# A change to a kernel

A Trainium2 kernel in raw Bass. Each change is traced through the code before it is run; then its result is given, and at the end why.

## The inputs

From the reference program:

~~~python
kernel_name = 'mk_flamingo_gated_d4_seqx_r4_3864b2'
~~~

The reference program's inputs, by name, type and shape:

~~~text
x: float32 [8, 256, 512]
ctx_2048: float32 [8, 256, 512]
g_xattn: float32 [4]
g_ffn: float32 [4]
L0_xattn_w: float32 [512]
L0_xattn_u: float32 [512]
L0_ffn_w_gate_up: float32 [2816, 512]
L0_ffn_w_down: float32 [512, 1408]
L0_ffn_norm_weight: float32 [512]
L1_xattn_Wq: float32 [512, 512]
L1_xattn_Wg: float32 [512, 512]
L1_xattn_bg: float32 [512]
L1_xattn_Wkv: float32 [1024, 512]
L1_xattn_Wo: float32 [512, 512]
L1_ffn_ln_gamma: float32 [512]
L1_ffn_ln_beta: float32 [512]
L1_ffn_spline_bases: float32 [64, 8, 16]
L1_ffn_spline_slopes: float32 [64, 8, 16]
L1_ffn_output_scale: float32 [64]
L2_xattn_time_decay: float32 [512]
L2_xattn_time_first: float32 [512]
L2_ffn_router_w: float32 [8, 512]
L2_ffn_down_w: float32 [8, 16, 512]
L2_ffn_up_w: float32 [8, 512, 16]
L3_xattn_decay: float32 []
L3_xattn_W_in: float32 [512, 512]
L3_xattn_b_in: float32 [512]
L3_xattn_W_out: float32 [512, 512]
L3_xattn_b_out: float32 [512]
L3_xattn_gamma: float32 [512]
L3_xattn_beta: float32 [512]
L3_ffn_Wq: float32 [512, 512]
L3_ffn_keys: float32 [4, 128, 2, 64]
L3_ffn_e_down: float32 [4096, 512]
L3_ffn_e_up: float32 [4096, 512]
~~~

## The kernel

This version passes the check below. Parts that the changes do not touch are left out, as marked.

~~~python
from contextlib import ExitStack
import concourse.bass as bass
from concourse import mybir
ALU = mybir.AluOpType
ACT = mybir.ActivationFunctionType
F32 = mybir.dt.float32
BF16 = mybir.dt.bfloat16
F32R = mybir.dt.float32r
U32 = mybir.dt.uint32
AX = mybir.AxisListType
P = 128
B, T, D = 8, 256, 512
N = B * T
NT = N // P
DC = D // P
TB = T // P
LN_EPS = 1e-5
# ... lines 18 to 21 left out
def here(i, h):
    return 2 * i + h + 3
def before(i, h):
    return 2 * i + h + 1
def both(i):
    return 2 * i + 4
class Phase:
# ... lines 29 to 31 left out
        self.sems, self.before = [], Phase.last
    def sb(self, name, shape, dt=F32):
        return self.ctx.enter_context(self.nc.sbuf_tensor(f"{self.name}_{name}", shape, dt))
    def ps(self, name, shape, dt=F32):
        return self.ctx.enter_context(self.nc.psum_tensor(f"{self.name}_{name}", shape, dt))
    def sem(self, name):
        s = self.held.enter_context(self.nc.semaphore(f"{self.name}_{name}"))
        self.sems.append(s)
        return s
    pair_sem = sem
# ... lines 42 to 48 left out
                def _(sp):
                    for s in self.sems:
                        sp.sem_clear(s)
# ... lines 52 to 59 left out
def count_from_two(eng, *sems):
    for s in sems:
        eng.sem_inc(s, 2)
def row_stats(dve, stats, m, var, w1, w2, step, at):
    dve.tensor_tensor(w1, stats[:, :, 1], stats[:, :, 4], ALU.add).then_inc(step, 1)
    dve.tensor_tensor(w2, stats[:, :, 1], stats[:, :, 4], ALU.subtract).then_inc(step, 1)
    dve.tensor_tensor(var, stats[:, :, 2], stats[:, :, 5], ALU.add).then_inc(step, 1)
    dve.wait_ge(step, at + 3)
    dve.tensor_scalar(m, w1, 0.5, None, ALU.mult).then_inc(step, 1)
    dve.scalar_tensor_tensor(w2, w2, 0.25, w2, ALU.mult, ALU.mult).then_inc(step, 1)
    dve.wait_ge(step, at + 5)
    dve.scalar_tensor_tensor(var, var, 1.0 / D, w2, ALU.mult, ALU.add).then_inc(step, 1)
    return at + 6
def rsqrt(dve, act_ask, act_said, asked, out, a, root, w, step, at):
    dve.wait_ge(step, at)
    dve.sem_inc(act_ask, 1)
    dve.wait_ge(act_said, asked)
    dve.reciprocal(out, root).then_inc(step, 1)
    dve.wait_ge(step, at + 1)
    dve.tensor_tensor(w, out, out, ALU.mult).then_inc(step, 1)
    dve.wait_ge(step, at + 2)
    dve.tensor_tensor(w, w, a, ALU.mult).then_inc(step, 1)
    dve.wait_ge(step, at + 3)
    dve.tensor_scalar(w, w, -0.5, 1.5, ALU.mult, ALU.add).then_inc(step, 1)
    dve.wait_ge(step, at + 4)
    dve.tensor_tensor(out, out, w, ALU.mult).then_inc(step, 1)
    return at + 5
# ... lines 87 to 97 left out
def wkv_phase(nc, R, A, name, gate, w_name, u_name, KV=None, rows_dram=None, raw=None):
    ph = Phase(nc, name)
    first = KV is not None
    X, ident, tg, stats = R["X"], R["ident"], R["tg"], R["stats"]
# ... lines 102 to 105 left out
    m, var, rstd, w1, w2, nm = (ph.sb(n, [P, NT]) for n in ("m", "var", "rstd", "w1", "w2", "nm"))
    root = w2 if first else ph.sb("root", [P, NT])
# ... lines 108 to 116 left out
    wu_in, v_in = ph.sem("wu_in"), [ph.sem(f"v_in{k}") for k in range(3)]
    step, var_ready, lnv_ready, rooted, nm_ready = (ph.sem(n) for n in ("step", "var", "lnv", "rooted", "nm"))
# ... lines 119 to 121 left out
    t_ready, m_ready, y_ready, yT_ready, x_ready = (ph.sem(n) for n in ("t", "mr", "y", "yT", "x"))
    own = not first
    if own:
        rowsum, part = ph.sb("rowsum", [P, NT]), ph.sb("part", [P, 1])
        dev = [ph.sb(f"dev{j}", [P, D], BF16) for j in range(TB)]
        part_made, mean_ready, dev_ready = ph.sem("part"), ph.sem("mean"), ph.sem("dev")
# ... lines 128 to 157 left out
    block = ph.start()
# ... lines 159 to 331 left out
    def _(act):
# ... lines 333 to 386 left out
        def deviate(b):
            act.wait_ge(mean_ready, b + 1)
            for j in range(TB):
# ... lines 390 to 392 left out
                act.activation(dev[j][:, :], X[:, t, :], ACT.Square, scale=-1.0, bias=stats[:, t, 1:2],
                               accum_out=stats[:, t, 2:3]).then_inc(dev_ready, 1)
# ... lines 395 to 494 left out
    def _(pool):
        if first:
# ... lines 497 to 499 left out
            pool.affine_select(out=ident[:, :], in_=ident[:, :], compare_op=ALU.not_equal, fill=1.0, base=0,
                               pattern=[[-1, P]], channel_multiplier=1).then_inc(zeroed, 1)
# ... lines 502 to 507 left out
        if own:
            pool.memset(part[:, :], 1.0 / D).then_inc(part_made, 1)
            pool.wait_ge(part_made, 1)
            for b in range(B if first else B - 1):
                pool.wait_ge(x_ready, TB * (b + 1))
                ts = slice(TB * b, TB * (b + 1))
# ... lines 514 to 516 left out
    def _(dve):
# ... lines 518 to 609 left out
        def add_to_x(b):
            for j in range(TB):
                t = TB * b + j
                dve.wait_ge(yT_ready, t + 1)
                dve.scalar_tensor_tensor(X[:, t, :], y_ps[j][:, :, :].rearrange("p c n -> p (c n)"),
                                         ntg[:, 0:1], X[:, t, :], ALU.mult, ALU.add).then_inc(x_ready, 1)
            for j in range(TB):
                t = TB * b + j
                dve.wait_ge(x_ready, t + 1)
                dve.bn_stats(stats[:, t, :], X[:, t, :])
# ... lines 620 to 682 left out
def ternary_phase(nc, R, A, wgu_q, holes, unit, wgu, wd, sums):
    ph = Phase(nc, "ternary")
    F = A["L0_ffn_w_downT"].shape[0]
    FC = F // P
    tot, scale = ph.sb("tot", [P, 2]), ph.sb("scale", [P, 2])
    s_ps = ph.ps("s_ps", [P, 35])
    added, step = ph.sem("added"), ph.sem("step")
    scaled, clipped, rounded, done, kept = (ph.sem(n) for n in ("scaled", "clipped", "rounded", "done", "kept"))
    block = ph.start()
# ... lines 692 to 697 left out
    def _(pe):
        ph.tidy(pe)
        pe.matmul(s_ps[:, :], lhsT=R["ones"][:, :], rhs=sums[:, :], start=True, stop=True).then_inc(added, 1)
    @block.scalar
    def _(act):
        act.wait_ge(step, 5)
        for w, _, k in parts[own:]:
            act.activation(w, w, ACT.Identity, scale=scale[:, k:k + 1], bias=R["magic"][:, 0:1]).then_inc(scaled, 1)
        for n, (w, q, _) in enumerate(parts[own:]):
            act.wait_ge(clipped, n + 1)
            if n == 2:
                act.wait_ge(done, 1)
            elif n:
                act.wait_ge(kept, 2 if n > 2 else 1)
            act.activation(q, w, ACT.Identity, bias=R["magic"][:, 1:2]).then_inc(done, 1)
# ... lines 713 to 745 left out
def bitnet_phase(nc, R, A, wgu_q, wd_q, unit, hq, Wh, Wl, Wr, bg, gate):
    ph = Phase(nc, "L0f")
    X, identb, tg, stats, magic = R["X"], R["identb"], R["tg"], R["stats"], R["magic"]
    F = wgu_q.shape[3]
# ... lines 750 to 752 left out
    m, var, r1, r2, root, w1, w2 = (ph.sb(n, [P, NT]) for n in ("m", "var", "r1", "r2", "root", "w1", "w2"))
# ... lines 754 to 765 left out
    nw_in, step, asked, rooted = ph.sem("nw_in"), ph.sem("step"), ph.sem("asked"), ph.sem("rooted")
# ... lines 767 to 770 left out
    gu_ready, rl_ready, sq_ready, hid_ready = (ph.pair_sem(n) for n in ("gu", "rl", "sq", "hid"))
    hm_ready, hc_ready, hr_ready, hs_ready, hk_ready, hq_ready = (ph.pair_sem(n) for n in ("hm", "hc", "hr", "hs", "hk", "hq"))
    h_turned, hqT_ready, o_ready, x_ready, st_ready = (ph.pair_sem(n) for n in ("h_turned", "hqT", "o", "x", "st"))
    block = ph.start()
# ... lines 775 to 785 left out
    def _(sp):
        sp.dma_start(nw[:, :], A["L0_ffn_norm_weight"].partition_broadcast(P)).then_inc(nw_in, 16)
        for k, n in enumerate(("L1_xattn_WqT", "L1_xattn_WgT", "L1_xattn_WoT")):
            sp.dma_start(Wr[:, k * DC:(k + 1) * DC, :], A[n].rearrange("(c p) n -> p c n", p=P)).then_inc(W_in, 16)
        sp.dma_start(bg[:, :], A["L1_xattn_bg"].rearrange("(c p) -> p c", p=P), allow_slow_non_contiguous=True).then_inc(W_in, 16)
        sp.wait_ge(W_in, 64)
        sp.wait_ge(Wl_ready, NT + 2)
# ... lines 793 to 889 left out
    def _(pool):
        count_from_two(pool, Wh_ready, Wl_ready, hq_ready)
        with pool.Fori(0, NT // 2) as i:
            for h in range(2):
                n = 2 * i + h
                pool.wait_ge(hk_ready, n + 3)
                pool.wait_ge(h_turned, n + 1)
                pool.tensor_tensor(hq[h][:, :], hid[h][:, :], magic[:, 1:2].to_broadcast([P, F]), ALU.add).then_inc(hq_ready, 1)
                pool.wait_ge(W_in, 64)
                pool.tensor_copy(Whs[:, bass.ds(n, 1), :], Wrs[:, bass.ds(n, 1), :]).then_inc(Wh_ready, 1)
                pool.wait_ge(Wh_ready, n + 3)
                pool.tensor_tensor(Wls[:, bass.ds(n, 1), :], Wrs[:, bass.ds(n, 1), :], Whs[:, bass.ds(n, 1), :].bitcast(F32),
                                   ALU.subtract).then_inc(Wl_ready, 1)
    @block.vector
    def _(dve):
# ... lines 905 to 930 left out
        def scale(n, h):
# ... lines 932 to 996 left out
def linear_attention_phase(nc, R, A, KV, Wh, Wl, bg, gate, room):
    ph = Phase(nc, "L1x")
    X, ident, tg, stats = R["X"], R["ident"], R["tg"], R["stats"]
# ... lines 1000 to 1004 left out
    m, var, rstd, root, w1, w2, nm = (ph.sb(n, [P, NT]) for n in ("m", "var", "rstd", "root", "w1", "w2", "nm"))
    nbg, eps = ph.sb("nbg", [P, DC]), ph.sb("eps", [P, 1])
# ... lines 1007 to 1016 left out
    step, lnv_ready, rooted, nm_ready, var_ready, cleared = (ph.sem(n) for n in ("step", "lnv", "rooted", "nm", "var", "cleared"))
# ... lines 1018 to 1021 left out
    agh_ready, agl_ready, o_ready, x_ready = (ph.sem(n) for n in ("agh", "agl", "o", "x"))
    block = ph.start()
# ... lines 1024 to 1027 left out
    def _(pool):
        for h in range(2):
            pool.memset(kv[h][:, :, :, :, :], 0.0).then_inc(cleared, 1)
        pool.wait_ge(cleared, 2)
        for u in range(NU):
            since(pool, nd_ready, DC * (u - 1))
            for b in range(2):
                g = slice((2 * u + b) * DC, (2 * u + b + 1) * DC)
                for n in range(P // HD):
                    d = slice(n * HD, (n + 1) * HD)
                    pool.tensor_copy(kv[u % 2][d, b, :, 0, d], KV[d, g, 0:HD])
                    last = pool.tensor_copy(kv[u % 2][d, b, :, 1, d], KV[d, g, HD:HD + 1].to_broadcast([HD, DC, HD]))
            last.then_inc(kv_ready, 1)
# ... lines 1041 to 1137 left out
    def _(dve):
# ... lines 1139 to 1165 left out
        def add_to_x(k):
            dve.wait_ge(o_ready, k + 1)
            dve.scalar_tensor_tensor(X[:, k, :], o_ps[k % 2][:, :], tg[:, gate:gate + 1], X[:, k, :], ALU.mult, ALU.add).then_inc(x_ready, 1)
# ... lines 1169 to 1215 left out
def linker(eng, sem, at=0):
    count = [at]
    def link(ins):
        count[0] += 1
        ins.then_inc(sem, 1)
        eng.wait_ge(sem, count[0])
        return count[0]
    return link
def spline_phase(nc, R, A, gate, mean):
    ph = Phase(nc, "L1f")
    X, ident, ones, tg, stats = R["X"], R["ident"], R["ones"], R["tg"], R["stats"]
    NTL, NCL, SL, GR = 64, 8, 8, 16
    NP = NT // 2
# ... lines 1229 to 1232 left out
    m, var, v0, r1, r2, root, w1, w2 = (ph.sb(n, [P, NT]) for n in ("m", "var", "v0", "r1", "r2", "root", "w1", "w2"))
# ... lines 1234 to 1254 left out
    step, chain, asked, rooted = ph.sem("step"), ph.sem("chain"), ph.sem("asked"), ph.sem("rooted")
    nm_ready, own_made, sigs_ready, xn_ready, x_turned, sgT_ready, scored = (
        ph.sem(n) for n in ("nm", "own", "sigs", "xn", "x_turned", "sgT", "scored"))
# ... lines 1258 to 1262 left out
    put_ready, x_ready, st_ready = ph.pair_sem("put"), ph.pair_sem("x"), ph.pair_sem("st")
# ... lines 1264 to 1268 left out
    c_in, w_in, b_in, d_in = [ph.sem(f"c_in{k}") for k in range(2)], ph.sem("w_in"), ph.sem("b_in"), ph.sem("d_in")
    kept, wsel_made, summed, copied, turned, turned_back, mixed, mixed_back, proj = (
        ph.sem(n) for n in ("kept", "wsel", "summed", "copied", "turned", "turned_back", "mixed", "mixed_back", "proj"))
    block = ph.start()
    @block.sync
    def _(sp):
        sp.dma_start(slopes[:, :, :], A["L1_ffn_spline_slopes"].rearrange("a b g -> (a b) g").rearrange("(c p) g -> p c g", p=P)).then_inc(sl_in, 16)
        sp.dma_start(gT[:, :], A["L1_ffn_ln_gamma"].rearrange("(c p) -> p c", p=P), allow_slow_non_contiguous=True).then_inc(row_in, 16)
        sp.dma_start(bT[:, :], A["L1_ffn_ln_beta"].rearrange("(c p) -> p c", p=P), allow_slow_non_contiguous=True).then_inc(row_in, 16)
        sp.dma_start(TAB[:, 0:SL * GR], A["L1_ffn_spline_bases"].rearrange("a b g -> a (b g)")).then_inc(tab_in, 16)
        sp.dma_start(TAB[:, SL * GR:2 * SL * GR], A["L1_ffn_spline_slopes"].rearrange("a b g -> a (b g)")).then_inc(tab_in, 16)
        sp.dma_start(TAB[:, SC:SC + 1], A["L1_ffn_output_scale"].unsqueeze(1)).then_inc(tab_in, 16)
        for k, n in enumerate(("L1_ffn_ln_gamma", "L1_ffn_ln_beta")):
            sp.dma_start(TAB[:, SC + 1 + k * SL:SC + 1 + (k + 1) * SL], A[n].rearrange("(a b) -> a b", b=SL)).then_inc(tab_in, 16)
        sp.dma_start(K[:, 0:1], A["L3_xattn_decay"].partition_broadcast(P)).then_inc(d_in, 16)
        sp.dma_start(bi[:, :], A["L3_xattn_b_in"].rearrange("(c p) -> p c", p=P), allow_slow_non_contiguous=True).then_inc(b_in, 16)
        for k in range(2):
            sp.dma_start(C[:, k * NT // 2:(k + 1) * NT // 2, :],
                         A["ctx"].rearrange("(t p) c -> p t c", p=P)[:, k * NT // 2:(k + 1) * NT // 2, :]).then_inc(c_in[k], 16)
        for w, n in ((Wi, "L3_xattn_W_inT"), (Wo, "L3_xattn_W_outT")):
            sp.dma_start(w[:, :, :], A[n].rearrange("(c p) n -> p c n", p=P)).then_inc(w_in, 16)
    @block.gpsimd
    def _(pool):
# ... lines 1292 to 1297 left out
        pool.affine_select(out=own[:, :, :], in_=own[:, :, :], compare_op=ALU.is_ge, fill=0.0, base=0,
                           pattern=[[P, DC], [-SL, NTL]], channel_multiplier=1).then_inc(own_made, 1)
        pool.wait_ge(own_made, 2)
        pool.affine_select(out=own[:, :, :], in_=own[:, :, :], compare_op=ALU.is_ge, fill=0.0, base=SL - 1,
                           pattern=[[-P, DC], [SL, NTL]], channel_multiplier=-1).then_inc(own_made, 1)
# ... lines 1303 to 1382 left out
    def _(act):
# ... lines 1384 to 1389 left out
        def signs(g, c):
# ... lines 1391 to 1393 left out
            act.activation(sgT[g % 2][:, c, :], t_ps[c % 2][:, :, :].rearrange("p t n -> p (t n)"), ACT.Sign,
                           scale=gT[:, c:c + 1], bias=bT[:, c:c + 1]).then_inc(sgT_ready, 1)
# ... lines 1396 to 1432 left out
    def _(dve):
# ... lines 1434 to 1436 left out
        dve.tensor_scalar(var[:, :], v0[:, :], LN_EPS, None, ALU.add).then_inc(step, 1)
        n = rsqrt(dve, asked, rooted, 1, r1[:, :], var[:, :], root[:, :], w1[:, :], step, n + 1)
        dve.wait_ge(step, n)
        link = linker(dve, chain)
# ... lines 1441 to 1449 left out
        dve.tensor_scalar(shift[:, :], shift[:, :], tg[:, gate:gate + 1], -1.0, ALU.mult, ALU.mult).then_inc(nm_ready, 1)
# ... lines 1451 to 1456 left out
        dve.tensor_tensor(sigs[:, :, :], own[:, :, :], ss[:, 0, :].unsqueeze(2).to_broadcast([P, DC, NTL]), ALU.mult).then_inc(sigs_ready, 1)
        dve.wait_ge(io_made, 3)
        H = NT // 2
        for k in range(2):
# ... lines 1461 to 1470 left out
            dve.tensor_tensor(OH[:, s, :], TS[:, s, :], KM[:, s].unsqueeze(2).to_broadcast([P, H, NTL]), ALU.is_equal).then_inc(oh_made, 1)
            dve.wait_ge(oh_made, k + 1)
            for i in range(k * NP // 2, (k + 1) * NP // 2):
                dve.wait_ge(xs_ready, before(i, 1))
                dve.tensor_tensor(sg[1][:, :].rearrange("p (b a) -> p a b", b=SL), XN[:, 2 * i + 1, :].rearrange("p (a b) -> p a b", b=SL),
                                  OH[:, 2 * i + 1, :].unsqueeze(2).to_broadcast([P, NTL, SL]), ALU.mult).then_inc(xm_dve, 1)
# ... lines 1477 to 1512 left out
        link(dve.tensor_tensor(U[:, :, :], XS[:, :, :], RNG[:, :, 1:2].to_broadcast([P, NT, SL]), ALU.add))
        link(dve.tensor_tensor(U[:, :, :], U[:, :, :], RG[:, :].unsqueeze(2).to_broadcast([P, NT, SL]), ALU.mult))
# ... lines 1515 to 1518 left out
        link(dve.tensor_tensor(GI[:, :, :], GI[:, :, :], Z[:, :, :], ALU.subtract))
        link(dve.tensor_tensor(U[:, :, :], U[:, :, :], GI[:, :, :], ALU.subtract))
        link(dve.tensor_tensor(KN[:, :, :], kio[:, :].unsqueeze(1).to_broadcast([P, NT * SL, GR]),
                               GI[:, :, :].rearrange("p t j -> p (t j)").unsqueeze(2).to_broadcast([P, NT * SL, GR]), ALU.is_equal))
# ... lines 1523 to 1527 left out
        link(dve.tensor_tensor(DL[:, :, :], DL[:, :, :], U[:, :, :], ALU.mult))
        link(dve.tensor_tensor(DL[:, :, :], DL[:, :, :], Z[:, :, :], ALU.add))
        link(dve.tensor_tensor(DL[:, :, :], DL[:, :, :], LUT[:, :, SC:SC + 1].to_broadcast([P, NT, SL]), ALU.mult))
        dve.tensor_scalar(DL[:, :, :], DL[:, :, :], tg[:, gate:gate + 1], None, ALU.mult).then_inc(dl_made, 1)
        dve.wait_ge(moved, NT)
        with dve.Fori(0, NP) as i:
            for h in range(2):
                t = 2 * i + h
                dve.wait_ge(put_ready, here(i, h))
                dve.tensor_tensor(X[:, t, :], X[:, t, :], sg[h][:, :], ALU.add).then_inc(x_ready, 1)
            for h in range(2):
                t = 2 * i + h
# ... lines 1540 to 1553 stand in the diff
    def two(n, shape):
        return [ph.sb(f"{n}{h}", shape) for h in range(2)]
    xn, xT, a, aT = two("xn", [P, D]), two("xT", [P, DC, P]), two("a", [P, EI]), two("aT", [P, P])
    t_ps = [ph.ps(f"t_ps{h}", [P, DC, P]) for h in range(2)]
    h_ps = [ph.ps(f"h_ps{h}", [P, EI + E]) for h in range(2)]
    a_ps = [ph.ps(f"a_ps{h}", [P, P]) for h in range(2)]
    o_ps = [ph.ps(f"o_ps{h}", [P, D]) for h in range(2)]
    w_in, step, chain, asked, rooted, iota_made = (ph.sem(n) for n in ("w_in", "step", "chain", "asked", "rooted", "iota"))
# ... lines 1562 to 1581 stand in the diff
                pe.wait_ge(xT_ready, before(i, h))
                for c in range(DC):
                    last = pe.transpose(t_ps[h][:, c, :], xn[h][:, c * P:(c + 1) * P], ident[:, :])
                last.then_inc(turned, 1)
        def down(i):
            for h in range(2):
                pe.wait_ge(xT_ready, here(i, h))
                pe.wait_ge(H_ready, before(i, h))
                pe.wait_ge(LG_ready, before(i, h))
                for c in range(DC):
                    last = pe.matmul(h_ps[h][:, :], lhsT=xT[h][:, c, :], rhs=W[:, c, :], start=(c == 0), stop=(c == DC - 1))
                last.then_inc(h_ready, 1)
        def turn_a(i):
            for h in range(2):
                pe.wait_ge(a_ready, here(i, h))
                pe.wait_ge(aT_ready, before(i, h))
                pe.transpose(a_ps[h][:, :], a[h][:, :], ident[:, :]).then_inc(a_turned, 1)
        def up_again(i):
            for h in range(2):
                pe.wait_ge(aT_ready, here(i, h))
# ... lines 1602 to 1607 stand in the diff
        down(NP - 1)
        turn_a(0)
        with pe.Fori(0, NP - 1) as i:
            up_again(i)
            turn_a(i + 1)
        up_again(NP - 1)
    @block.scalar
    def _(act):
        count_from_two(act, xT_ready, H_ready, LG_ready, aT_ready)
        act.wait_ge(asked, 1)
        act.activation(root[:, :], var[:, :], ACT.Sqrt).then_inc(rooted, 1)
        act.activation(w3[:, :], tg[:, 0:1], ACT.Silu)
        def copy_turned(i, h):
            act.wait_ge(turned, here(i, h))
            act.wait_ge(h_ready, before(i, h))
            act.activation(xT[h][:, :, :], t_ps[h][:, :, :], ACT.Copy).then_inc(xT_ready, 1)
        def keep_hidden(i, h):
            act.wait_ge(h_ready, here(i, h))
            act.activation(H[:, 2 * i + h, :], h_ps[h][:, 0:EI], ACT.Silu).then_inc(H_ready, 1)
            act.activation(LG[:, 2 * i + h, :], h_ps[h][:, EI:EI + E], ACT.Copy).then_inc(LG_ready, 1)
        for h in range(2):
            copy_turned(0, h)
        with act.Fori(0, NP - 1) as i:
# ... lines 1631 to 1637 left out
        with act.Fori(0, NP) as i:
            for h in range(2):
                act.wait_ge(a_turned, here(i, h))
                act.wait_ge(o_ready, before(i, h))
                act.activation(aT[h][:, :], a_ps[h][:, :], ACT.Copy).then_inc(aT_ready, 1)
    @block.vector
    def _(dve):
        count_from_two(dve, xn_ready, a_ready, x_ready, st_ready)
        n = row_stats(dve, stats, m[:, :], var[:, :], w1[:, :], w2[:, :], step, 0)
        dve.wait_ge(step, n)
        dve.tensor_scalar(var[:, :], var[:, :], LN_EPS, None, ALU.add).then_inc(step, 1)
        n = rsqrt(dve, asked, rooted, 1, rstd[:, :], var[:, :], root[:, :], w1[:, :], step, n + 1)
        dve.wait_ge(step, n)
        with dve.Fori(0, NP) as i:
            for h in range(2):
                t = 2 * i + h
# ... lines 1654 to 1661 stand in the diff
        link(dve.tensor_reduce(MX[:, :], LG[:, :, :], AX.X, ALU.add))
        link(dve.reciprocal(MX[:, :], MX[:, :]))
        link(dve.tensor_tensor(WT[:, :, :], LG[:, :, :], MX[:, :].unsqueeze(2).to_broadcast([P, NT, E]), ALU.mult))
        link(dve.tensor_copy(RM[:, :, :], WT[:, :, :]))
        dve.wait_ge(iota_made, 1)
        for k in range(2):
            link(dve.tensor_reduce(MX[:, :], RM[:, :, :], AX.X, ALU.max))
            link(dve.tensor_tensor(K1[:, :, :], RM[:, :, :], MX[:, :].unsqueeze(2).to_broadcast([P, NT, E]), ALU.is_equal))
            link(dve.tensor_tensor(K1[:, :, :], K1[:, :, :], FI[:, :].unsqueeze(1).to_broadcast([P, NT, E]), ALU.mult))
            link(dve.tensor_reduce(MX[:, :], K1[:, :, :], AX.X, ALU.max))
            link(dve.tensor_tensor(K1[:, :, :], K1[:, :, :], MX[:, :].unsqueeze(2).to_broadcast([P, NT, E]), ALU.is_equal))
            if k == 0:
# ... lines 1674 to 1679 left out
        def weigh(i):
            for h in range(2):
                t = 2 * i + h
                dve.wait_ge(a_turned, before(i, h))
                dve.tensor_tensor(a[h][:, :].rearrange("p (e k) -> p e k", k=I),
                                  H[:, bass.ds(t, 1), :].rearrange("p t (e k) -> p (t e) k", k=I),
                                  WT[:, bass.ds(t, 1), :].rearrange("p a b -> p (a b)").unsqueeze(2).to_broadcast([P, E, I]),
                                  ALU.mult).then_inc(a_ready, 1)
        def add_to_x(i):
            for h in range(2):
                t = 2 * i + h
                dve.wait_ge(o_ready, here(i, h))
                dve.scalar_tensor_tensor(X[:, t, :], o_ps[h][:, :], tg[:, gate:gate + 1], X[:, t, :], ALU.mult, ALU.add).then_inc(x_ready, 1)
            for h in range(2):
                t = 2 * i + h
                dve.wait_ge(x_ready, here(i, h))
                dve.bn_stats(stats[:, t, :], X[:, t, :]).then_inc(st_ready, 1)
        weigh(0)
        with dve.Fori(0, NP - 1) as i:
            weigh(i + 1)
# ... lines 1700 to 1810 stand in the diff
    X, ident, stats = R["X"], R["ident"], R["stats"]
    NP = NT // 2
    HD, NK, KB = 4, 128, 8
    S = HD * KB
    E1 = A["L3_ffn_e_down"].shape[0]
    NQ, TG = 3, NT - NG
    tg = R["tg"]
    xT = ph.sb("xT", [P, DC, N])
    m, var, rstd, root, w1, w2 = (ph.sb(n, [P, NT]) for n in ("m", "var", "rstd", "root", "w1", "w2"))
    nm = ph.sb("nm", [P, NT])
    def two(n, shape, dt=F32):
        return [ph.sb(f"{n}{h}", shape, dt) for h in range(2)]
# ... lines 1823 to 1825 left out
    I, FW, PK = ph.sb("I", [P, 2, 2, S]), ph.sb("FW", [P, NT, S]), ph.sb("PK", [P, NT, S])
# ... lines 1827 to 1831 left out
    t_ps = [ph.ps(f"t_ps{h}", [P, DC, P]) for h in range(2)]
    q_ps = [ph.ps(f"q_ps{h}", [P, HD, P]) for h in range(2)]
    s_ps = [ph.ps(f"s_ps{h}", [P, 2 * HD, NK]) for h in range(2)]
    nm_ready, zeroed, io_made = ph.sem("nm"), ph.sem("zeroed"), ph.sem("io")
    step, chain, asked, rooted, xT_out, found, masked, keys_kept = ph.sem("step"), ph.sem("chain"), ph.sem("asked"), ph.sem("rooted"), ph.sem("xT_out"), ph.sem("found"), ph.sem("masked"), ph.sem("keys_kept")
    xn_ready, turned, xT_ready, q_ready, qT_ready, s_ready, sims_ready = (ph.pair_sem(n) for n in ("xn", "turned", "xT", "q", "qT", "s", "sims"))
    best_ready, at_ready, sums_ready, fin_ready, pk_ready, kept = (ph.pair_sem(n) for n in ("best", "at", "sums", "fin", "pk", "kept"))
    block = ph.start()
    @block.sync
    def _(sp):
        for q in range(NQ):
            sp.wait_ge(xT_ready, 4 * q + 6)
            sp.dma_start(xT_dram[q], xT[:, :, q * 4 * P:(q + 1) * 4 * P]).then_inc(xT_out, 16)
        sp.wait_ge(xT_out, 16 * NQ)
    @block.gpsimd
    def _(pool):
        for k, v in enumerate((-(KB - 1) / 2, KB * MAGIC, -KB * MAGIC)):
            pool.memset(near[:, k:k + 1], v).then_inc(zeroed, 1)
        pool.wait_ge(zeroed, 3)
        pool.iota(kio[:, 0, :], pattern=[[KB, KB]], base=0, channel_multiplier=0, allow_small_or_imprecise_dtypes=True).then_inc(io_made, 1)
        pool.iota(kio[:, 1, :], pattern=[[1, KB]], base=0, channel_multiplier=0, allow_small_or_imprecise_dtypes=True).then_inc(io_made, 1)
        with pool.Fori(0, NP) as i:
            pool.wait_ge(kept, both(i))
            for k in range(3):
                pool.tensor_tensor(rank[:, 0, :, :], rank[:, 0 if k else 1, :, :],
                                   near[:, k:k + 1].unsqueeze(2).to_broadcast([P, 2, S]), ALU.add).then_inc(found, 1)
                pool.wait_ge(found, FS * i + k + 1)
            pool.tensor_tensor(rank[:, 1, :, :], rank[:, 1, :, :], rank[:, 0, :, :], ALU.subtract).then_inc(found, 1)
            for j in range(2):
                pool.wait_ge(masked, 2 * i + 1 + j)
                M4 = M2[:, j, :, :].rearrange("p (a s) k -> p a s k", s=KB)
                pool.tensor_tensor(M4, M4, I[:, j, :, :].rearrange("p t (n k) -> p (t n) k", k=KB).unsqueeze(2).to_broadcast([P, 2 * HD, KB, KB]),
                                   ALU.mult).then_inc(found, 1)
    @block.tensor
    def _(pe):
        count_from_two(pe, turned, q_ready, s_ready)
        ph.tidy(pe)
        def pair(i, *regroup):
            for h in range(2):
                pe.wait_ge(xn_ready, here(i, h))
                pe.wait_ge(xT_ready, before(i, h))
# ... lines 1873 to 1875 left out
            for h in range(2):
                pe.wait_ge(xT_ready, here(i, h))
                pe.wait_ge(qT_ready, before(i, h))
# ... lines 1879 to 1885 left out
            for h in range(2):
                pe.wait_ge(qT_ready, here(i, h))
                pe.wait_ge(sims_ready, before(i, h))
# ... lines 1889 to 1896 left out
    def _(act):
        count_from_two(act, xn_ready, xT_ready, qT_ready, sims_ready)
        act.wait_ge(asked, 1)
        act.activation(root[:, :], var[:, :], ACT.Sqrt).then_inc(rooted, 1)
        def normalise(t, h):
            act.activation(xn[h][:, :], X[:, t, :], ACT.Identity, bias=nm[:, bass.ds(t, 1)], scale=rstd[:, bass.ds(t, 1)]).then_inc(xn_ready, 1)
        def pair(i, more):
            for h in range(2):
                t = 2 * i + h
                act.wait_ge(turned, here(i, h))
                act.activation(xT[:, :, bass.ds(t * P, P)], t_ps[h][:, :, :], ACT.Copy).then_inc(xT_ready, 1)
# ... lines 1908 to 1910 left out
            for h in range(2):
                act.wait_ge(q_ready, here(i, h))
                act.wait_ge(s_ready, before(i, h))
# ... lines 1914 to 1989 left out
        link = linker(dve, chain)
# ... lines 1991 to 2005 left out
def retrieve_phase(nc, R, A, name, xT_dram, rows_dram, first, second, idx, wts, stat, gate, out):
    ph = Phase(nc, name)
    X, tg = R["X"], R["tg"]
    NQ, CH = 3, 512
    TG, S, SG, LAG, ND = NT - NG, 32, 8, 12, 5
# ... lines 2011 to 2013 left out
    NP = EB // 2
    GR = CH // 4 // EB
# ... lines 2016 to 2043 left out
    summed, y_ready, stored = ph.sem("summed"), ph.sem("y"), ph.sem("stored")
# ... lines 2045 to 2051 left out
    block = ph.start()
    @block.sync
    def _(sp):
        def load_down(n, h):
            sp.wait_ge(edl_ready, n + 1)
            sp.dma_start(ed[h][:, :, :], A["L3_ffn_e_down"][bass.ds(n % EB, 1)].rearrange("e p c k -> p (e c) k")).then_inc(ed_in[h], 16)
        def load_up(n, h):
            sp.wait_ge(eul_ready, n + 1)
            sp.dma_start(eu[h][:, :], A["L3_ffn_e_up"][bass.ds(n % EB, 1)].rearrange("e p c -> p (e c)")).then_inc(eu_in[h], 16)
        load_up(0, 0)
        load_down(0, 0)
        load_down(1, 1)
        load_up(1, 1)
        with sp.Fori(1, NQ * NP) as i:
            load_down(2 * i, 0)
            load_down(2 * i + 1, 1)
            load_up(2 * i, 0)
            load_up(2 * i + 1, 1)
# ... lines 2070 to 2162 left out
    def _(act):
# ... lines 2164 to 2185 left out
        def one_hot(n, h):
# ... lines 2187 to 2191 left out
            for g in range(GR):
                last = act.activation(oh1[h][:, g, :], oh1[h][:, g, :], ACT.Relu, scale=minus[:, n * GR + g:n * GR + g + 1],
                                      bias=first[:, 1, n * GR + g:n * GR + g + 1])
# ... lines 2195 to 2243 left out
    def _(dve):
# ... lines 2245 to 2263 left out
        def split_x(q):
            for c in range(DC):
                dve.wait_ge(xh_ready, DC * q + c + 1)
                dve.tensor_tensor(xl[:, c, :], xc[:, c, :], xh[:, c, :].bitcast(F32), ALU.subtract).then_inc(xl_ready, 1)
        def down_low(n, h):
            dve.wait_ge(edh_ready, n + 3)
            dve.tensor_tensor(edl[h][:, :, :], ed[h][:, :, :], edh[h][:, :, :].bitcast(F32), ALU.subtract).then_inc(edl_ready, 1)
        def up_low(n, h):
            dve.wait_ge(euh_ready, n + 3)
            dve.tensor_tensor(eul[h][:, :], eu[h][:, :], euh[h][:, :].bitcast(F32), ALU.subtract).then_inc(eul_ready, 1)
        def dot(j):
# ... lines 2275 to 2277 left out
            dve.scalar_tensor_tensor(gd[j % ND][:, :], gd[j % ND][:, :], 1.0, xs[:, j // S, :], ALU.mult, ALU.mult,
                                     accum_out=hid[:, j:j + 1]).then_inc(dotted, 1)
# ... lines 2280 to 2323 left out
        for t in range(NG):
            dve.tensor_scalar(xs[:, t, :], X[:, TG + t, :], stat[:, 0, t:t + 1], stat[:, 1, t:t + 1],
                              ALU.subtract, ALU.mult).then_inc(xs_ready, 1)
# ... lines 2327 to 2330 left out
        for q in range(NQ):
# ... lines 2332 to 2337 left out
            for a in range(tiles[q]):
                dve.scalar_tensor_tensor(X[:, 4 * q + a, :], o_ps[a][:, :], tg[:, gate:gate + 1], X[:, 4 * q + a, :],
                                         ALU.mult, ALU.add).then_inc(y_ready, 1)
    ph.end()
def build(nc, A, out):
    with ExitStack() as ctx:
        def sb(name, shape, dt=F32):
            return ctx.enter_context(nc.sbuf_tensor(name, shape, dt))
        R = {"ident": sb("ident", [P, P]), "identb": sb("identb", [P, P], BF16), "ones": sb("ones", [P, P]),
             "tg": sb("tg", [P, 8]), "stats": sb("stats", [P, NT, 6]), "magic": sb("magic", [P, 2])}
        F = A["L0_ffn_w_downT"].shape[0]
        rows = nc.dram_tensor("rows", (4096, D), F32, kind="Internal").ap()
        xT = nc.dram_tensor("xT", (3, P, DC, D), F32, kind="Internal").ap()
        with nc.sbuf_tensor("X", [P, NT, D], F32) as X:
            R["X"] = X
            with nc.sbuf_tensor("KV", [P, B * DC, 33], F32) as KV, nc.sbuf_tensor("wgu", [P, DC, 2 * F], F32) as wgu, \
                    nc.sbuf_tensor("sums", [P, 35], F32) as sums, nc.sbuf_tensor("unit", [P, 3], F32) as unit:
# ... lines 2355 to 2357 left out
                with nc.sbuf_tensor("wd", [P, F // P, D], F32) as wd:
                    wkv_phase(nc, R, A, "L0x", 0, "L0_xattn_w", "L0_xattn_u", KV, raw=(wgu, wd, sums))
                    ternary_phase(nc, R, A, wgu_q, holes, unit, wgu, wd, sums)
                with nc.sbuf_tensor("Wh", [P, 3 * DC, D], F32R) as Wh, nc.sbuf_tensor("Wl", [P, 3 * DC, D], F32R) as Wl, \
                        nc.sbuf_tensor("bg", [P, DC], F32) as bg:
                    with nc.sbuf_tensor("Wr", [P, 3 * DC, D], F32) as Wr:
                        bitnet_phase(nc, R, A, wgu_q, wd_q, unit, holes[:, 4:6, :], Wh, Wl, Wr, bg, 4)
                    linear_attention_phase(nc, R, A, KV, Wh, Wl, bg, 1, wgu[:, :, :].rearrange("p c n -> p (c n)"))
            late = ExitStack()
            mean, first, second = (late.enter_context(nc.sbuf_tensor(n, s, d)) for n, s, d in (
                ("mean", [B, D], F32), ("first", [P, 2, NT * 32], F32), ("second", [P, NT * 32], BF16)))
            idx, wts, stat = (late.enter_context(nc.sbuf_tensor(n, s, d)) for n, s, d in (
# ... lines 2370 to 2378 stand in the diff
def kernel(**inputs):
    import numpy as np
    import concourse.bacc as bacc
    from concourse.bass_utils import run_bass_kernel_spmd
    def rows(name, n):
        return np.ascontiguousarray(inputs[name]).reshape(n, -1)
    def turned(name, n):
        return np.ascontiguousarray(rows(name, n).T)
    laid = {
        "x": rows("x", N),
        "ctxT": turned("ctx_2048", N),
# ... lines 2390 to 2402 left out
        **{n: inputs[n] for n in ("L3_xattn_b_in", "L3_xattn_b_out", "L3_xattn_gamma", "L3_xattn_beta")},
        "L3_ffn_Wq": inputs["L3_ffn_Wq"],
# ... lines 2405 to 2410 left out
    arrays, A = {}, {}
# ... lines 2412 to 2414 left out
        A[name] = nc.dram_tensor(f"in_{name}", a.shape, mybir.dt.from_np(a.dtype), kind="ExternalInput").ap()
# ... lines 2416 to 2419 left out
~~~

## The check

Each version is built for the chip and then run in the instruction-level simulator with its race detector on. The run must end, and the outputs must be finite and agree with the reference within bounds. A version can fail by a data race, a semaphore race, a deadlock, NaN or inf, wrong values, a read of memory that it has not written, or a refusal by the build. The simulator fills memory that was never written with NaN and refuses most reads of bytes that still belong to an earlier tile. The race detector takes semaphore waits and drains, with what follows from them, as order. Queue order serves between TensorE's matmuls and transposes, except in the row-tile case below; on another engine it does not order a compute instruction's write after an earlier compute instruction's read, whatever the distance. It also counts as data races, when nothing orders them, two engines on one PSUM bank and 32-partition quadrant, reads included; two matmuls from different row tiles of one tiling mode into one bank and quadrant; and two Pool instructions in which different Q7 cores both read or both write the same 16 partitions, the cores being counted from each operand's start partition. A wait on an engine's compute instruction covers its earlier compute instructions. Most reads of SBUF or PSUM bytes last written under another tensor's name are refused, padding included.

## Change 1, to the kernel above

~~~diff
--- before.py
+++ after.py
@@ -1540,14 +1540,14 @@
                 dve.wait_ge(x_ready, here(i, h))
                 dve.bn_stats(stats[:, t, :], X[:, t, :]).then_inc(st_ready, 1)
     ph.end()
-def experts_phase(nc, R, A, gate):
+def experts_phase(nc, R, A, gate, late_gate, mean, Wq, Kd, gamma, beta, pr, sel):
     ph = Phase(nc, "L2f")
     X, ident, tg, stats = R["X"], R["ident"], R["tg"], R["stats"]
     E, I = 8, 16
     EI = E * I
     NP = NT // 2
     m, var, rstd, root, w1, w2 = (ph.sb(n, [P, NT]) for n in ("m", "var", "rstd", "root", "w1", "w2"))
-    w3 = ph.sb("w3", [P, 1])
+    w3, bo, bmean = ph.sb("w3", [P, 1]), ph.sb("bo", [B, D]), ph.sb("bmean", [B, 2])
     W, up = ph.sb("W", [P, DC, EI + E]), ph.sb("up", [P, D])
     H, LG = ph.sb("H", [P, NT, EI]), ph.sb("LG", [P, NT, E])
     MX, WT, FI, K1, MK, RM = ph.sb("MX", [P, NT]), ph.sb("WT", [P, NT, E]), ph.sb("FI", [P, E]), ph.sb("K1", [P, NT, E]), ph.sb("MK", [P, NT, E]), ph.sb("RM", [P, NT, E])
@@ -1562,20 +1562,35 @@
     xn_ready, turned, xT_ready, h_ready, H_ready, LG_ready = (ph.pair_sem(n) for n in ("xn", "turned", "xT", "h", "H", "LG"))
     ex_asked, ex_ready = ph.sem("ex_asked"), ph.sem("ex")
     a_ready, a_turned, aT_ready, o_ready, x_ready, st_ready = (ph.pair_sem(n) for n in ("a", "a_turned", "aT", "o", "x", "st"))
+    v_in, Kd_zero, route_in, sel_made = (ph.sem(n) for n in ("v_in", "Kd_zero", "route_in", "sel_made"))
     block = ph.start()
     @block.sync
     def _(sp):
         sp.dma_start(W[:, :, 0:EI], A["L2_ffn_downT"].rearrange("(c p) n -> p c n", p=P)).then_inc(w_in, 16)
         sp.dma_start(W[:, :, EI:EI + E], A["L2_ffn_routerT"].rearrange("(c p) n -> p c n", p=P)).then_inc(w_in, 16)
         sp.dma_start(up[:, :], A["L2_ffn_up"]).then_inc(w_in, 16)
+        sp.dma_start(bo[:, :], A["L3_xattn_b_out"].partition_broadcast(B)).then_inc(v_in, 16)
+        sp.dma_start(gamma[:, :], A["L3_xattn_gamma"].partition_broadcast(P)).then_inc(v_in, 16)
+        sp.dma_start(beta[:, :], A["L3_xattn_beta"].partition_broadcast(P)).then_inc(v_in, 16)
+        sp.dma_start(Wq[:, :, :], A["L3_ffn_Wq"].rearrange("(c p) n -> p c n", p=P)).then_inc(route_in, 16)
+        sp.wait_ge(Kd_zero, 1)
+        for j in range(2):
+            sp.dma_start(Kd[j * 64:(j + 1) * 64, :, j * P:(j + 1) * P],
+                         A["L3_ffn_keys"][j].rearrange("d h k -> d h k")).then_inc(route_in, 16)
+        sp.wait_ge(route_in, 48)
     @block.gpsimd
     def _(pool):
         pool.iota(FI[:, :], pattern=[[-1, E]], base=E, channel_multiplier=0, allow_small_or_imprecise_dtypes=True).then_inc(iota_made, 1)
+        pool.memset(Kd[:, :, :], 0.0).then_inc(Kd_zero, 1)
+        pool.memset(sel[:, :, :], 0.0).then_inc(sel_made, 1)
+        pool.wait_ge(sel_made, 1)
+        pool.affine_select(out=sel[:, :, :], in_=sel[:, :, :], compare_op=ALU.not_equal, fill=1.0, base=0,
+                           pattern=[[-1, B], [0, P]], channel_multiplier=1).then_inc(sel_made, 1)
+        pool.wait_ge(sel_made, 2)
     @block.tensor
     def _(pe):
         count_from_two(pe, turned, h_ready, a_turned, o_ready)
         ph.tidy(pe)
-        pe.wait_ge(w_in, 48)
         def turn(i):
             for h in range(2):
                 pe.wait_ge(xn_ready, here(i, h))
@@ -1602,6 +1617,7 @@
                 pe.wait_ge(x_ready, before(i, h))
                 pe.matmul(o_ps[h][:, :], lhsT=aT[h][:, :], rhs=up[:, :], start=True, stop=True).then_inc(o_ready, 1)
         turn(0)
+        pe.wait_ge(w_in, 48)
         with pe.Fori(0, NP - 1) as i:
             turn(i + 1)
             down(i)
@@ -1654,8 +1670,14 @@
                 dve.wait_ge(turned, before(i, h))
                 dve.tensor_scalar(xn[h][:, :], X[:, t, :], m[:, bass.ds(t, 1)], rstd[:, bass.ds(t, 1)],
                                   ALU.subtract, ALU.mult).then_inc(xn_ready, 1)
+        link = linker(dve, chain)
+        dve.wait_ge(v_in, 48)
+        link(dve.scalar_tensor_tensor(pr[:, :], mean[:, :], 1.0, bo[:, :], ALU.mult, ALU.add, accum_out=bmean[:, 0:1]))
+        link(dve.tensor_scalar(bmean[:, 1:2], bmean[:, 0:1], 1.0 / D, None, ALU.mult))
+        link(dve.tensor_scalar(pr[:, :], pr[:, :], bmean[:, 1:2], None, ALU.subtract))
+        link(dve.tensor_scalar(gamma[:, :], gamma[:, :], tg[:, late_gate:late_gate + 1], None, ALU.mult))
+        link(dve.tensor_scalar(beta[:, :], beta[:, :], tg[:, late_gate:late_gate + 1], None, ALU.mult))
         dve.wait_ge(LG_ready, 2 * NP + 2)
-        link = linker(dve, chain)
         link(dve.tensor_reduce(MX[:, :], LG[:, :, :], AX.X, ALU.max))
         dve.tensor_tensor(LG[:, :, :], LG[:, :, :], MX[:, :].unsqueeze(2).to_broadcast([P, NT, E]), ALU.subtract).then_inc(ex_asked, 1)
         dve.wait_ge(ex_ready, 1)
@@ -1700,111 +1722,115 @@
             add_to_x(i)
         add_to_x(NP - 1)
     ph.end()
-def decay_phase(nc, R, A, gate, mean, Wq, Kd):
+def decay_phase(nc, R, gamma, beta, pr, sel):
     ph = Phase(nc, "L3x")
-    X, tg, stats = R["X"], R["tg"], R["stats"]
-    NP = NT // 2
-    m, var, rstd, root, w1, w2 = (ph.sb(n, [P, NT]) for n in ("m", "var", "rstd", "root", "w1", "w2"))
+    X, stats = R["X"], R["stats"]
+    HT = NT // 2
+    m, var, rstd, root, w1, w2, mid, nmid, sq, rowsum = (
+        ph.sb(n, [P, NT]) for n in ("m", "var", "rstd", "root", "w1", "w2", "mid", "nmid", "sq", "rowsum"))
+    eps = ph.sb("eps", [P, 1])
     Y = ph.sb("Y", [P, NT, D])
-    st2 = ph.sb("st2", [P, NT, 6])
-    sel = ph.sb("sel", [B, B, P])
-    gamma, beta, bo = ph.sb("gamma", [P, D]), ph.sb("beta", [P, D]), ph.sb("bo", [B, D])
-    pr, SB = ph.sb("pr", [B, D]), ph.sb("SB", [P, B, D])
     z = [ph.sb(f"z{h}", [P, D]) for h in range(2)]
-    b_ps = [ph.ps(f"b_ps{h}", [P, D]) for h in range(2)]
-    bo_in, v_in, proj_back = ph.sem("bo_in"), ph.sem("v_in"), ph.sem("proj_back")
-    step, asked, rooted, sel_made = (ph.sem(n) for n in ("step", "asked", "rooted", "sel"))
-    spread, SB_ready = ph.pair_sem("spread"), ph.pair_sem("SB")
-    y_ready, y_stat, z_ready, xb_ready, x_ready = (ph.pair_sem(n) for n in ("y", "y_stat", "z", "xb", "x"))
-    row_made = ph.sem("row_made")
-    Kd_zero, route_in = ph.sem("Kd_zero"), ph.sem("route_in")
+    dev = [ph.sb(f"dev{h}", [P, D], BF16) for h in range(2)]
+    b_ps = [ph.ps(f"b_ps{b}", [P, D]) for b in range(B)]
+    step, asked, rooted, eps_made, spread = (ph.sem(n) for n in ("step", "asked", "rooted", "eps_made", "spread"))
+    mid_ready, y_ready, sq_ready, root_ready, z_ready, xb_ready, x_ready, mean_ready, st_ready = (
+        ph.sem(n) for n in ("mid", "y", "sq", "root", "z", "xb", "x", "mean", "st"))
     block = ph.start()
-    @block.sync
-    def _(sp):
-        sp.dma_start(bo[:, :], A["L3_xattn_b_out"].partition_broadcast(B)).then_inc(bo_in, 16)
-        sp.dma_start(gamma[:, :], A["L3_xattn_gamma"].partition_broadcast(P)).then_inc(v_in, 16)
-        sp.dma_start(beta[:, :], A["L3_xattn_beta"].partition_broadcast(P)).then_inc(v_in, 16)
-        sp.dma_start(Wq[:, :, :], A["L3_ffn_Wq"].rearrange("(c p) n -> p c n", p=P)).then_inc(route_in, 16)
-        sp.wait_ge(Kd_zero, 1)
-        for j in range(2):
-            sp.dma_start(Kd[j * 64:(j + 1) * 64, :, j * P:(j + 1) * P],
-                         A["L3_ffn_keys"][j].rearrange("d h k -> d h k")).then_inc(route_in, 16)
-        sp.wait_ge(route_in, 48)
     @block.gpsimd
     def _(pool):
-        count_from_two(pool, xb_ready)
-        pool.memset(Kd[:, :, :], 0.0).then_inc(Kd_zero, 1)
-        pool.memset(sel[:, :, :], 0.0).then_inc(sel_made, 1)
-        pool.wait_ge(sel_made, 1)
-        pool.affine_select(out=sel[:, :, :], in_=sel[:, :, :], compare_op=ALU.not_equal, fill=1.0, base=0,
-                           pattern=[[-1, B], [0, P]], channel_multiplier=1).then_inc(sel_made, 1)
-        pool.wait_ge(row_made, 2)
-        with pool.Fori(0, NP) as i:
-            for h in range(2):
-                pool.wait_ge(y_ready, here(i, h))
-                pool.tensor_tensor(X[:, 2 * i + h, :], X[:, 2 * i + h, :], beta[:, :], ALU.add).then_inc(xb_ready, 1)
+        pool.memset(eps[:, :], LN_EPS).then_inc(eps_made, 1)
+        for t in range(NT):
+            pool.wait_ge(y_ready, t + 1)
+            pool.tensor_tensor(X[:, t, :], X[:, t, :], beta[:, :], ALU.add).then_inc(xb_ready, 1)
     @block.tensor
     def _(pe):
-        count_from_two(pe, spread)
+        for b in range(B):
+            pe.matmul(b_ps[b][:, :], lhsT=sel[:, b, :], rhs=pr[:, :], start=True, stop=True).then_inc(spread, 1)
         ph.tidy(pe)
-        pe.wait_ge(proj_back, 1)
-        pe.wait_ge(sel_made, 2)
-        for b in range(B):
-            pe.wait_ge(SB_ready, before(b // 2, b % 2))
-            pe.matmul(b_ps[b % 2][:, :], lhsT=sel[:, b, :], rhs=pr[:, :], start=True, stop=True).then_inc(spread, 1)
     @block.scalar
     def _(act):
-        count_from_two(act, SB_ready)
-        for n in range(2):
-            act.wait_ge(asked, n + 1)
-            act.activation(root[:, :], var[:, :], ACT.Sqrt).then_inc(rooted, 1)
-            if n == 0:
-                for b in range(B):
-                    act.wait_ge(spread, here(b // 2, b % 2))
-                    act.activation(SB[:, b, :], b_ps[b % 2][:, :], ACT.Copy).then_inc(SB_ready, 1)
+        act.wait_ge(asked, 1)
+        act.activation(root[:, :], var[:, :], ACT.Sqrt).then_inc(rooted, 1)
+        act.wait_ge(mid_ready, 2)
+        for g in range(2):
+            for t in range(HT * g, HT * (g + 1)):
+                act.wait_ge(y_ready, t + 1)
+                if t >= 2:
+                    act.wait_ge(sq_ready, t - 1)
+                act.activation(dev[t % 2][:, :], Y[:, t, :], ACT.Square, bias=nmid[:, t:t + 1],
+                               accum_out=sq[:, t:t + 1]).then_inc(sq_ready, 1)
+            if g == 0:
+                act.wait_ge(eps_made, 1)
+            ts = slice(HT * g, HT * (g + 1))
+            act.wait_ge(sq_ready, HT * (g + 1))
+            act.activation(root[:, ts], sq[:, ts], ACT.Sqrt, scale=1.0 / D, bias=eps[:, 0:1]).then_inc(root_ready, 1)
+        for t in range(NT - 1):
+            act.wait_ge(x_ready, t + 1)
+            act.activation(stats[:, t, 1:5:3], rowsum[:, t:t + 1].to_broadcast([P, 2]), ACT.Copy, scale=1.0 / D).then_inc(mean_ready, 1)
+            act.wait_ge(mean_ready, t + 1)
+            if t < 2:
+                act.wait_ge(sq_ready, NT)
+            else:
+                act.wait_ge(st_ready, t - 1)
+            act.activation(dev[t % 2][:, :], X[:, t, :], ACT.Square, scale=-1.0, bias=stats[:, t, 1:2],
+                           accum_out=stats[:, t, 2:3]).then_inc(st_ready, 1)
     @block.vector
     def _(dve):
-        count_from_two(dve, y_ready, y_stat, z_ready, x_ready)
-        dve.wait_ge(bo_in, 16)
-        dve.tensor_tensor(pr[:, :], mean[:, :], bo[:, :], ALU.add).then_inc(proj_back, 1)
         n = row_stats(dve, stats, m[:, :], var[:, :], w1[:, :], w2[:, :], step, 0)
+        dve.memset(stats[:, 0:NT - 1, 5:6], 0.0)
         dve.wait_ge(step, n)
         dve.tensor_scalar(var[:, :], var[:, :], LN_EPS, None, ALU.add).then_inc(step, 1)
         n = rsqrt(dve, asked, rooted, 1, rstd[:, :], var[:, :], root[:, :], w1[:, :], step, n + 1)
         dve.wait_ge(step, n)
-        dve.wait_ge(v_in, 32)
-        dve.tensor_scalar(gamma[:, :], gamma[:, :], tg[:, gate:gate + 1], None, ALU.mult).then_inc(row_made, 1)
-        dve.tensor_scalar(beta[:, :], beta[:, :], tg[:, gate:gate + 1], None, ALU.mult).then_inc(row_made, 1)
-        with dve.Fori(0, NP) as i:
+        dve.tensor_tensor(mid[:, :], m[:, :], rstd[:, :], ALU.mult).then_inc(mid_ready, 1)
+        dve.scalar_tensor_tensor(nmid[:, :], m[:, :], -1.0, rstd[:, :], ALU.mult, ALU.mult).then_inc(mid_ready, 1)
+        def make_y(t):
+            if t % TB == 0:
+                dve.wait_ge(spread, t // TB + 1)
+            dve.scalar_tensor_tensor(Y[:, t, :], X[:, t, :], rstd[:, t:t + 1], b_ps[t // TB][:, :], ALU.mult, ALU.add).then_inc(y_ready, 1)
+        def scale_y(g, n):
+            ts = slice(HT * g, HT * (g + 1))
+            dve.wait_ge(sq_ready, HT * (g + 1))
+            dve.tensor_scalar(var[:, ts], sq[:, ts], 1.0 / D, LN_EPS, ALU.mult, ALU.add).then_inc(step, 1)
+            dve.wait_ge(root_ready, g + 1)
+            dve.reciprocal(w2[:, ts], root[:, ts]).then_inc(step, 1)
+            dve.wait_ge(step, n + 2)
+            dve.tensor_tensor(w1[:, ts], w2[:, ts], w2[:, ts], ALU.mult).then_inc(step, 1)
+            dve.wait_ge(step, n + 3)
+            dve.tensor_tensor(w1[:, ts], w1[:, ts], var[:, ts], ALU.mult).then_inc(step, 1)
+            dve.wait_ge(step, n + 4)
+            dve.tensor_scalar(w1[:, ts], w1[:, ts], -0.5, 1.5, ALU.mult, ALU.add).then_inc(step, 1)
+            dve.wait_ge(step, n + 5)
+            dve.tensor_tensor(w2[:, ts], w2[:, ts], w1[:, ts], ALU.mult).then_inc(step, 1)
+            dve.wait_ge(step, n + 6)
+            return n + 6
+        def add_to_x(i):
             for h in range(2):
                 t = 2 * i + h
-                dve.wait_ge(SB_ready, i + 3)
-                dve.scalar_tensor_tensor(Y[:, t, :], X[:, t, :], rstd[:, bass.ds(t, 1)], SB[:, i, :], ALU.mult, ALU.add).then_inc(y_ready, 1)
+                if i:
+                    dve.wait_ge(x_ready, t - 1)
+                dve.scalar_tensor_tensor(z[h][:, :], Y[:, t, :], mid[:, t:t + 1], gamma[:, :], ALU.subtract, ALU.mult).then_inc(z_ready, 1)
             for h in range(2):
                 t = 2 * i + h
-                dve.wait_ge(y_ready, here(i, h))
-                dve.bn_stats(st2[:, t, :], Y[:, t, :]).then_inc(y_stat, 1)
-        dve.wait_ge(y_stat, 2 * NP + 2)
-        n = row_stats(dve, st2, m[:, :], var[:, :], w1[:, :], w2[:, :], step, n)
-        dve.wait_ge(step, n)
-        dve.tensor_scalar(var[:, :], var[:, :], LN_EPS, None, ALU.add).then_inc(step, 1)
-        n = rsqrt(dve, asked, rooted, 2, rstd[:, :], var[:, :], root[:, :], w1[:, :], step, n + 1)
-        dve.wait_ge(step, n)
-        dve.wait_ge(row_made, 2)
-        with dve.Fori(0, NP) as i:
-            for h in range(2):
-                t = 2 * i + h
-                dve.wait_ge(x_ready, before(i, h))
-                dve.scalar_tensor_tensor(z[h][:, :], Y[:, t, :], m[:, bass.ds(t, 1)], gamma[:, :], ALU.subtract, ALU.mult).then_inc(z_ready, 1)
-            for h in range(2):
-                t = 2 * i + h
-                dve.wait_ge(z_ready, here(i, h))
-                dve.wait_ge(xb_ready, here(i, h))
-                dve.scalar_tensor_tensor(X[:, t, :], z[h][:, :], rstd[:, bass.ds(t, 1)], X[:, t, :], ALU.mult, ALU.add).then_inc(x_ready, 1)
-            for h in range(2):
-                t = 2 * i + h
-                dve.wait_ge(x_ready, here(i, h))
-                dve.bn_stats(stats[:, t, :], X[:, t, :])
+                dve.wait_ge(z_ready, t + 1)
+                dve.wait_ge(xb_ready, t + 1)
+                if t < NT - 1:
+                    dve.scalar_tensor_tensor(X[:, t, :], z[h][:, :], w2[:, t:t + 1], X[:, t, :], ALU.mult, ALU.add,
+                                             accum_out=rowsum[:, t:t + 1]).then_inc(x_ready, 1)
+                else:
+                    dve.scalar_tensor_tensor(X[:, t, :], z[h][:, :], w2[:, t:t + 1], X[:, t, :], ALU.mult, ALU.add).then_inc(x_ready, 1)
+        dve.wait_ge(mid_ready, 2)
+        for t in range(NT):
+            make_y(t)
+        n = scale_y(0, n + 0)
+        for i in range(HT // 2):
+            add_to_x(i)
+        n = scale_y(1, n)
+        for i in range(HT // 2, HT):
+            add_to_x(i)
+        dve.wait_ge(x_ready, NT)
+        dve.bn_stats(stats[:, NT - 1, :], X[:, NT - 1, :])
     ph.end()
 def route_phase(nc, R, A, name, xT_dram, first, second, idx, wts, stat, gate, Wq, Kd):
     ph = Phase(nc, name)
@@ -2370,9 +2396,11 @@
                 ("idx", [P, NG * 32], U32), ("wts", [P, NG * 32], F32), ("stat", [P, 2, NG], F32)))
             spline_phase(nc, R, A, 5, mean)
             wkv_phase(nc, R, A, "L2x", 2, "L2_xattn_time_decay", "L2_xattn_time_first", rows_dram=rows)
-            experts_phase(nc, R, A, 6)
             with nc.sbuf_tensor("Wq", [P, DC, D], F32) as Wq, nc.sbuf_tensor("Kd", [P, 4, 2 * P], F32) as Kd:
-                decay_phase(nc, R, A, 3, mean, Wq, Kd)
+                with nc.sbuf_tensor("gamma", [P, D], F32) as gamma, nc.sbuf_tensor("beta", [P, D], F32) as beta, \
+                        nc.sbuf_tensor("pr", [B, D], F32) as pr, nc.sbuf_tensor("sel", [B, B, P], F32) as sel:
+                    experts_phase(nc, R, A, 6, 3, mean, Wq, Kd, gamma, beta, pr, sel)
+                    decay_phase(nc, R, gamma, beta, pr, sel)
                 route_phase(nc, R, A, "L3r", xT, first, second, idx, wts, stat, 7, Wq, Kd)
             retrieve_phase(nc, R, A, "L3f", xT, rows, first, second, idx, wts, stat, 7, out)
             late.close()
~~~

### Trace

1. Hunks in order.
   - The `experts_phase` signature gains `late_gate, mean, Wq, Kd, gamma, beta, pr, sel`, plus new SBUF `bo`, `bmean`.
   - It gains semaphores `v_in, Kd_zero, route_in, sel_made`. SP gains the loads of `bo`, `gamma`, `beta`, `Wq`, `Kd`, and Pool gains the `Kd` and `sel` builds.
   - PE's `w_in` wait moves behind `turn(0)`.
   - DVE creates `link` earlier and prepares `pr`, `gamma`, `beta`.
   - `decay_phase` is rewritten: eight `b_ps` tensors, `mid/nmid/sq/rowsum/eps/dev`, unrolled loops counting from zero, and ScalarE statistics.
   - `build` allocates the four shared tensors around both phases.

2. Experts, SP. `v_in` gets 3 x 16 = 48 and DVE waits for 48, the full total, so no partial completion can satisfy it. `route_in` gets `Wq` plus two key loads, 48, and SP waits for 48. The key loads land in `Kd` after `sp.wait_ge(Kd_zero, 1)`, which covers the whole-tensor memset. `w_in` still reaches 48 from its own three loads.

3. Experts, Pool. The `sel` memset increments to 1, is waited on, then `affine_select` makes 2, also waited on. All operands start at partition 0, so a given partition stays with one Q7 core. `sel` is [8, 8, 128], and the pattern is the former one.

4. Experts, PE. Does `turn(0)` read `W`? Its lines transpose `xn[h]` with `ident` into `t_ps[h]`, and neither comes from `w_in`. The first reader of `W` is `down`, after the moved wait, and `up` is read later still.

5. Experts, DVE. `chain` had no earlier use, and its linker starts at 0 in either position. The sequence is `pr = mean + bo` with its sum in `bmean[:, 0:1]`; times 1/D; `pr -= bmean[:, 1:2]`; then `gamma` and `beta` times the gate. Each link waits for its own count, so in-place reads follow completed writes. `bo` and `mean` both have 8 partitions. Could these waits block the xn loop? They stand after that loop and depend only on SP loads issued before SP's `Kd_zero` wait. No cycle arises.

6. Space. Experts grows by about 8 KiB (`Wq`), 4 (`Kd`), 2+2+2 (`gamma, beta, pr`), 4 (`sel`) and 2 (`bo`), 24 KiB in all. Beside it stand `X` (32 KiB) and printed phase tensors of perhaps 30 KiB, far below 208 KiB. Decay holds `X`, `Y` at 32 KiB each and small tensors. PSUM: eight `[P, 512]` fp32 tensors fill exactly eight banks; no persistent PSUM tensor is printed.

7. Decay, PE. Matmul b reads `sel[:, b, :]` and `pr`, written in experts by Pool and DVE. Both writers waited for their last writes inside experts, and `ph.end()` and `ph.start()` part the phases; their bodies are left out. The matmuls now precede `ph.tidy(pe)`, whose body is left out too. The printed `self.before` suggests it treats the previous phase's semaphores, while the matmuls raise this phase's `spread`. No printed line makes the order wrong. Each matmul has its own bank, so the removed `SB_ready` slot wait has no slot left to protect.

8. Decay, DVE opening. `row_stats` returns 6, the epsilon add makes 7, and `rsqrt` at 7 returns 12, which is waited for. The new memset writes `stats[:, 0:15, 5:6]`. Is it a write after an unfinished read of column 5? That read is the third increment, and `dve.wait_ge(step, at + 3)` runs inside `row_stats` before the memset. It is closed. The memset has no increment, but ScalarE's later `stats` writes follow `x_ready`, and a wait on a later DVE instruction covers it.

9. `make_y`. At t=0 it waits `spread` 1 and reads bank 0; at t=7, tile index 3, `spread` 4 was awaited at t=6; at t=15 it reads bank 7 after `spread` 8. Each op has one PSUM tensor input, and PE and DVE never share a live bank. Pool adds `beta` to `X[:, t]` after `y_ready` t+1, hence after DVE's read.

10. Arithmetic. `Y = X*rstd + pr'`, with `pr'` centred over D. True centred y is `(X-m)*rstd + pr'` = `Y - mid`, where `mid = m*rstd`. ScalarE squares `Y + nmid` and sums into `sq`; `sq/D` is the variance that the removed `st2` statistics gave. `z = (Y-mid)*gamma`, then times `w2` plus `X+beta`. The old second mean equalled `-mid`'s counterpart plus the mean of pr.

11. That last sentence is loose: the old mean of Y was `mid + mean(pr+bo)`; removing the row mean beforehand leaves `mid`. The results agree.

12. ScalarE first loop. `dev[t % 2]` at t=2 waits `sq_ready` 1 (t=0 done); at t=15 it waits 14 (t=13 done). After t=7 it waits 8 and `eps_made`, and writes `root[:, 0:8]`. Was DVE done with the old `root`? `mid_ready` 2 follows DVE's waited reciprocal. `bias=eps` is written before use.

13. `scale_y(0, 12)`. Waits `sq_ready` 8; `var` makes 13, reciprocal into `w2` 14, wait 14, then 15, 16, 17, 18 each waited. `w1, w2, var` had their prior readers completed by step 12 and `rooted`. The second call starts from 18 on columns 8:16 and ends at 24. ScalarE's g=1 pass needs only `y_ready`, already issued, so no cycle.

14. `add_to_x`. i=0 uses no slot wait. At i=1, h=0, t=2: `x_ready` 1 means t=0 released `z[0]`. At t=15: `x_ready` 14 means t=13 released `z[1]`. The ranges 0..3 and 4..7 cover t=0..15. The write of `X` waits `xb_ready` t+1. `rowsum` is written for t<15, precisely those read.

15. ScalarE last loop, t=0..14. `1:5:3` selects columns 1 and 4, matching a two-element source. `mean_ready` t+1 precedes the bias read. `dev` reuse waits `sq_ready` 16 for t<2, then `st_ready` t-1. Next `row_stats`: (mean+mean)*0.5, difference 0, and column 2 plus zero over D, which is correct. The other engine's `bn_stats` touches only tile 15, after `x_ready` 16.

16. Operands. `accum_out` on `scalar_tensor_tensor` is already used in `dot`; there the scalar is 1.0 and the second op a multiply, yet a dot product needs a plain sum, so the sum with an add should hold. The `w2` pointer scalar is an ordinary [P, 1] operand. ScalarE's bias pointer, Square and accumulator match `deviate`. All SBUF inputs start in one quadrant.

17. Forecast. Nothing found leads to a failure. The riskiest new access is the reuse of `stats` columns by memset and ScalarE, closed by `dve.wait_ge(step, at + 3)` and `act.wait_ge(x_ready, t + 1)`. What remains uncertain is the unseen `tidy` and the accumulator form. A pass is expected.

Verdict before the run: it passes the check (chance of passing: 87 in 100).

### Result

The version passed the check. It also gave the right result on a Trainium2 chip.

## Why change 1 passed

A near version failed with a data race:

~~~text
RaceCondition: Single-core race (core 0)
READ(sel) without proper synchronization with prior op WRITE(sel) which is Pool instruction #171, but this READ is only synchronized with Pool instructions through #170.
Prior Instruction I-7049 :  PL TensorScalarAffineSelect out=[dt.float32@sel_set:[[1024, 8], [1, 1024]]] in=[R[Pool_val_1065353216_7050], dt.float32@sel_set:[[1024, 8], [1, 1024]]] base=0 pattern=[[-1, 8], [0, 128]] channel_multiplier=1 compare_op=AluOpType.not_equal fill_value=nan  update:S[L2f_sel_made]++1
[cut]
~~~

From that version to this one:

~~~diff
--- before.py
+++ after.py
@@ -1587,4 +1587,5 @@
         pool.affine_select(out=sel[:, :, :], in_=sel[:, :, :], compare_op=ALU.not_equal, fill=1.0, base=0,
                            pattern=[[-1, B], [0, P]], channel_multiplier=1).then_inc(sel_made, 1)
+        pool.wait_ge(sel_made, 2)
     @block.tensor
     def _(pe):
~~~

The place that could most easily have broken is the handover of `sel` between phases. Before the change, `decay_phase` built `sel` itself, and TensorE held `pe.wait_ge(sel_made, 2)` before its first matmul. Now Pool fills `sel` in `experts_phase`, and TensorE in `decay_phase` reads it through `lhsT=sel[:, b, :]` with no wait on that semaphore. What protects it is `pool.wait_ge(sel_made, 2)` straight after the `affine_select`: Pool cannot leave the experts block until that write has completed. `pr`, the other matmul operand, is protected alike by the `link` waits on `chain`.

The near version lacked exactly that line. Its message names the `affine_select` write as Pool instruction #171 and says the read is synchronized only through #170. The printed part of the message, which is cut, does not name the reader; it is likely the first `b_ps` matmul. The memset was already covered by `pool.wait_ge(sel_made, 1)`.

The deciding rule comes from the message together with the check: crossing the phase boundary did not cover a Pool write whose increment nobody waited for. The bodies of `ph.end()` and `ph.tidy` are left out, so how the boundary joins engines is not printed. The Trainium skill's GPSIMD page agrees in kind: completion gates only what waits on the instruction's semaphore. The passing version also gave the right result on the chip.

The trace in hindsight. The forecast was right. Steps 3 and 7 decided it: step 3 records that count 2 is "also waited on", and step 7 ties this to the matmuls. Step 17 nevertheless named the `stats` columns as the riskiest access.
Step 11 is false in "`mid + mean(pr+bo)`": the old `pr` already was `mean + bo`, so the old mean of Y was `mid` plus the row mean of `pr`. The conclusion stands.
Step 13 is false in "needs only `y_ready`": that pass also waits `sq_ready` at t-1 and then at 16, both raised by ScalarE itself, so there is still no cycle.
Step 7 rested on the left-out `tidy` and phase join, step 16 on a guess about the accumulator's sum. The result settles both doubts for this version.

To carry over. When a buffer's producer moves into an earlier phase, the consumer's semaphore wait is dropped and the phase boundary does not cover the producing engine's last write, as here for Pool, check that the engine waits for that write, or drains, before that phase ends. A wait on the preceding write does not cover the last one.
